# Spectral-diffusion plus layer-norm kernel: rescheduled TensorE transposes, redistributed residual subtraction, and a reworked tail with reused buffers and a fused epsilon

A Trainium2 kernel in raw Bass, reviewed for correctness before it was run.

## The reference

~~~python
import numpy as np
import jax
import jax.numpy as jnp
def _softmax(x, axis=-1):
    return jax.nn.softmax(x, axis=axis)
def _gelu(x):
    return jax.nn.gelu(x, approximate=True)
def _silu(x):
    return jax.nn.silu(x)
def _sigmoid(x):
    return jax.nn.sigmoid(x)
def _layernorm(x, axis=-1, eps=1e-05):
    m = jnp.mean(x, axis=axis, keepdims=True)
    v = jnp.var(x, axis=axis, keepdims=True)
    return (x - m) / jnp.sqrt(v + eps)
def _scatter_add(tgt, idx, src, axis=0):
    return tgt.at[idx].add(src)
def _segment_sum(src, seg, n):
    return jax.ops.segment_sum(src, seg, n)
kernel_name = 'mk_adj_resnorm_d1_adj_r2_84101d'
def setup_inputs(seed: int=0):
    np.random.seed(seed)
    _w = jnp.asarray
    def _rec_inputs():
        import jax
        import jax.numpy as jnp
        _gk = jax.random.key(seed)
        x = -0.0005207 + 1.001 * jax.random.normal(jax.random.fold_in(_gk, 1), (4096, 128), jnp.float32)
        _a = jax.random.bernoulli(jax.random.fold_in(_gk, 2), 0.00195312, (4096, 4096))
        _a = jnp.logical_or(_a, jnp.swapaxes(_a, -1, -2))
        _a = jnp.logical_or(_a, jnp.eye(4096, dtype=bool))
        _af = _a.astype(jnp.float32)
        _af = _af * jax.random.uniform(jax.random.fold_in(_gk, 3), (4096, 4096), jnp.float32, 0.05, 5.41998)
        adj = _af
        return (x, adj)
    x, adj = _rec_inputs()
    def _L0_gnn_setup():
        import jax, jax.numpy as jnp
        import numpy as np
        N = 4096
        C = 128
        key = jax.random.key(seed)
        k1, k2, k3 = jax.random.split(key, 3)
        x = jax.random.normal(k1, (N, C), dtype=jnp.float32)
        evals = jax.random.uniform(k2, (N,), dtype=jnp.float32)
        evecs = jax.random.normal(k3, (N, N), dtype=jnp.float32)
        t = jnp.ones((1,), dtype=jnp.float32)
        return {'x': x, 'evals': evals, 'evecs': evecs, 't': t}
    _L0_gnn_all = _L0_gnn_setup()
    _L0_gnn_in = {k: v for k, v in _L0_gnn_all.items() if k in ('evals', 't')}
    del _L0_gnn_all
    return {'x': x, 'adj': adj, 'L0_gnn_evals': _L0_gnn_in['evals'], 'L0_gnn_t': _L0_gnn_in['t']}
def reference(x, adj, L0_gnn_evals, L0_gnn_t):
    import jax
    import jax.numpy as jnp
    def _L0_gnn_ref(x, evals, evecs, t):
        import jax, jax.numpy as jnp
        import numpy as np
        N = 4096
        C = 128
        t_eff = jnp.clip(t[0], 1e-08, None)
        x_spec = jnp.einsum('nk,nc->kc', evecs, x)
        coefs = jnp.exp(-evals * t_eff)[:, None]
        out = jnp.einsum('nk,kc->nc', evecs, coefs * x_spec)
        return out
    x = _layernorm(x + _L0_gnn_ref(x, L0_gnn_evals, adj, L0_gnn_t), axis=-1)
    return x
_drawn_inputs = setup_inputs
def setup_inputs(seed=0):
    import zlib
    import numpy as np
    out = dict(_drawn_inputs(seed))
    spreads = {}
    factors = {}
    for name, (base, spread) in spreads.items():
        noise = np.random.default_rng([zlib.crc32(name.encode()), seed]).standard_normal(out[name].shape)
        drawn = base * np.exp(spread * noise) if base else spread * noise
        out[name] = jnp.asarray(drawn.astype(out[name].dtype))
    for name, factor in factors.items():
        out[name] = (out[name] * factor).astype(out[name].dtype)
    return out
~~~

## The kernel before

This version passed the check below.

~~~python
from contextlib import ExitStack
import concourse.bass as bass
from concourse import mybir
F32 = mybir.dt.float32
F32R = mybir.dt.float32r
ACT = mybir.ActivationFunctionType
ALU = mybir.AluOpType
P = 128
SQ = 32
N = 4096
C = 128
KB = 512
JT = KB // P
PAIR = 2 * P
GROUP = 2 * PAIR
BLOCKS = N // KB
GROUPS = N // GROUP
QUARTERS = GROUPS // 2
RAW = 4
ROW_SLOTS = 4
V_COLS = 448
EPS = 1e-5
T_MIN = 1e-8
ODD_AT = [2, 4, 6, 7]
LAST_ORDER = [0, 2, 1, 4, 3, 6, 5, 7]
def build(nc, x, adj, evals, t, out):
    ctx = ExitStack()
    with ctx:
        def sb(name, shape, dt=F32):
            return ctx.enter_context(nc.sbuf_tensor(name, shape, dt))
        def pb(name, shape):
            return ctx.enter_context(nc.psum_tensor(name, shape, F32))
        def sem(name):
            return ctx.enter_context(nc.semaphore(name))
        raw = sb("raw", [P, RAW, 2 * KB])
        a_hi = sb("a_hi", [P, 2, 2 * KB], F32R)
        a_lo = sb("a_lo", [P, 2, 2 * KB], F32R)
        x_hi = sb("x_hi", [P, N // P * C], F32R)
        x_lo = sb("x_lo", [P, N // P * C], F32R)
        at_hi = sb("at_hi", [P, JT, QUARTERS * GROUP], F32R)
        at_lo = sb("at_lo", [P, JT, QUARTERS * GROUP], F32R)
        b_raw = sb("b_raw", [P, 2, 2 * KB])
        b_sq = sb("b_sq", [P, 2, JT, PAIR])
        bt_hi = sb("bt_hi", [P, JT, GROUP], F32R)
        bt_lo = sb("bt_lo", [P, JT, GROUP], F32R)
        bt_hi_pairs = bt_hi[:].rearrange("p (i j) n -> p i (j n)", i=2)
        bt_lo_pairs = bt_lo[:].rearrange("p (i j) n -> p i (j n)", i=2)
        xspec = sb("xspec", [P, KB])
        y_full = xspec[:].rearrange("p (j c) -> p j c", c=C)
        y_hi = sb("y_hi", [P, JT, C], F32R)
        y_lo = sb("y_lo", [P, JT, C], F32R)
        outT = sb("outT", [P, N])
        ident = sb("ident", [P, P])
        coef = sb("coef", [P, N // P])
        t_col = sb("t_col", [P, 1])
        neg_t = sb("neg_t", [P, 1])
        stat6 = sb("stat6", [P, 4, 6])
        mean_var = sb("mean_var", [P, 2, 4, 2])
        var_eps = sb("var_eps", [P, 2, 4])
        std = sb("std", [P, 2, 4])
        rstd = sb("rstd", [P, 2, 4])
        shift = sb("shift", [P, 2, 4])
        ps_spec = pb("ps_spec", [P, KB])
        ps_y = pb("ps_y", [P, JT, C])
        ps_t = pb("ps_t", [P, 2, JT, PAIR])
        ps_out = pb("ps_out", [P, 2, GROUP])
        identity_zeroed = sem("identity_zeroed")
        identity_ready = sem("identity_ready")
        evals_loaded = sem("evals_loaded")
        t_loaded = sem("t_loaded")
        neg_t_ready = sem("neg_t_ready")
        coef_ready = sem("coef_ready")
        x_loaded = [sem(f"x_loaded{n}") for n in range(QUARTERS)]
        x_turned = sem("x_turned")
        x_hi_ready = sem("x_hi_ready")
        x_lo_ready = sem("x_lo_ready")
        raw_loaded = [sem(f"raw_loaded{i}") for i in range(RAW)]
        hi_ready = sem("hi_ready")
        lo_v_ready = sem("lo_v_ready")
        lo_g_ready = sem("lo_g_ready")
        spec_done = sem("spec_done")
        turned = [sem(f"turned{k}") for k in range(2)]
        at_hi_ready = sem("at_hi_ready")
        at_lo_ready = sem("at_lo_ready")
        b_loaded = [sem(f"b_loaded{k}") for k in range(2)]
        c_loaded = [sem(f"c_loaded{k}") for k in range(2)]
        b_turned = sem("b_turned")
        bt_hi_ready = sem("bt_hi_ready")
        bt_lo_ready = [sem(f"bt_lo_ready{k}") for k in range(2)]
        xspec_ready = sem("xspec_ready")
        xspec_turned = sem("xspec_turned")
        y_full_ready = sem("y_full_ready")
        y_hi_ready = sem("y_hi_ready")
        y_ready = sem("y_ready")
        group_done = sem("group_done")
        group_added = sem("group_added")
        rows_turned = sem("rows_turned")
        stats_ready = sem("stats_ready")
        mean_ready = sem("mean_ready")
        var_ready = sem("var_ready")
        std_ready = sem("std_ready")
        rstd_ready = sem("rstd_ready")
        norm_ready = sem("norm_ready")
        normed = sem("normed")
        stored = [sem(f"stored{n}") for n in range(ROW_SLOTS)]
        adj_pairs = adj.rearrange("(r t p) k -> r p t k", t=2, p=P)
        adj_strips = adj.rearrange("(r s n) k -> r n s k", s=PAIR // SQ, n=SQ)
        x_quarters = x.rearrange("(g m p) c -> g p m c", g=QUARTERS, p=P)
        out_groups = out.rearrange("(g m p) c -> g p m c", m=GROUP // P, p=P)
        XQ = N // QUARTERS // P * C
        x_stage = [b_raw[:, 0], b_raw[:, 1],
                   b_sq[:, 0].rearrange("p j n -> p (j n)"), b_sq[:, 1].rearrange("p j n -> p (j n)")]
        def k_tiles(cols):
            return cols.rearrange("p (k j) -> p j k", j=JT)
        def final_bank(g):
            return ps_t[:, (g // 2) % 2, 2 * (g % 2):2 * (g % 2) + 2, :].rearrange("p j n -> p (j n)")
        def rows(s):
            return raw[:, 2 + s // 2 % 2, (s % 2) * GROUP:(s % 2 + 1) * GROUP]
        def a_slot(i, first):
            i = i % 4 if first else i % 2
            if i < 2:
                return a_hi[:, i], a_lo[:, i]
            return bt_hi_pairs[:, i - 2], bt_lo_pairs[:, i - 2]
        def strips_slot(o, k):
            return (raw if o % 2 else b_raw)[:, k]
        def odd_parts(o):
            if o % 2 == 0:
                return bt_hi[:], bt_lo[:]
            return tuple(m[:].rearrange("p i (j n) -> p (i j) n", n=GROUP) for m in (a_hi, a_lo))
        def over_blocks(eng, begin, quarter, unroll=False):
            def one(b, first, last):
                begin(b, first)
                if unroll:
                    for q in range(QUARTERS - 1):
                        quarter(b, q, first, last, False)
                else:
                    with eng.Fori(0, QUARTERS - 1) as q:
                        quarter(b, q, first, last, False)
                quarter(b, QUARTERS - 1, first, last, True)
            one(0, True, False)
            with eng.Fori(1, BLOCKS - 1) as b:
                one(b, False, False)
            one(BLOCKS - 1, False, True)
        block = ctx.enter_context(nc.Block())
        @block.sync
        def _(sp):
            def load_pair(i, b, q):
                sp.dma_start(raw[:, i].rearrange("p (t k) -> p t k", t=2),
                             adj_pairs[bass.ds(q * 4 + i, 1), :, :, bass.ds(b * KB, KB)]
                             .rearrange("r p t k -> p (r t) k")).then_inc(raw_loaded[i], 16)
            def load_strips(k, b, q, slot=None, loaded=b_loaded):
                slot = b_raw[:, k] if slot is None else slot
                strips = adj_strips[bass.ds(q * 4 + 2 + k, 1), :, :, bass.ds(b * KB, KB)]
                for a in range(P // SQ):
                    src = strips[:, :, :, a * P:(a + 1) * P]
                    sp.dma_start(slot[a * SQ:(a + 1) * SQ].rearrange("n (s c) -> n s c", c=P),
                                 src.rearrange("r n s c -> n (r s) c")).then_inc(loaded[k], 16)
            def load_quarter(u, strips=True):
                for i in range(RAW):
                    if i < 2 and strips:
                        sp.wait_ge(b_turned, u * 2 + (i - 9))
                        load_strips(i, u // QUARTERS - 1, u % QUARTERS)
                    sp.wait_ge(lo_v_ready, u * 4 + (i - 3))
                    sp.wait_ge(lo_g_ready, u * 4 + (i - 3))
                    if i < 2:
                        sp.wait_ge(turned[i], u)
                    load_pair(i, u // QUARTERS, u % QUARTERS)
            def load_x(n):
                sp.dma_start(x_stage[n].rearrange("p (m c) -> p m c", c=C), x_quarters[n])\
                    .then_inc(x_loaded[n], 16)
            for i in range(RAW):
                load_pair(i, 0, 0)
                if i == 0:
                    load_x(0)
            load_x(1)
            load_quarter(1, strips=False)
            load_x(2)
            load_x(3)
            load_quarter(2, strips=False)
            load_quarter(3, strips=False)
            sp.wait_ge(x_lo_ready, QUARTERS // 2)
            sp.wait_ge(x_turned, GROUPS // 2)
            for k in range(2):
                load_strips(k, 0, 0)
            for i in range(RAW):
                if i < 2:
                    sp.wait_ge(turned[i], QUARTERS)
                sp.wait_ge(lo_v_ready, 4 * QUARTERS + i - 3)
                sp.wait_ge(lo_g_ready, 4 * QUARTERS + i - 3)
                load_pair(i, 1, 0)
            with sp.Fori(QUARTERS + 1, BLOCKS * QUARTERS) as u:
                load_quarter(u)
            last = BLOCKS * QUARTERS
            for o in range(QUARTERS):
                for k in range(2):
                    if o == 1:
                        sp.wait_ge(lo_v_ready, last * 4 + (k - 3))
                        sp.wait_ge(lo_g_ready, last * 4 + (k - 3))
                        sp.wait_ge(turned[k], last)
                    else:
                        before = last + o - (1 if o == 0 else 2)
                        sp.wait_ge(b_turned, (before - QUARTERS) * 2 + k + 1)
                    load_strips(k, BLOCKS - 1, o, strips_slot(o, k), c_loaded if o % 2 else b_loaded)
            for s in range(GROUPS):
                sp.wait_ge(normed, s + 1)
                sp.dma_start(out_groups[LAST_ORDER[s]], rows(s).rearrange("p (m c) -> p m c", c=C))\
                    .then_inc(stored[s % ROW_SLOTS], 16)
            for n in range(ROW_SLOTS):
                sp.wait_ge(stored[n], 16 * GROUPS // ROW_SLOTS)
        @block.scalar
        def _(act):
            act.dma_start(coef[:].rearrange("p (b j) -> p b j", j=JT),
                          evals.rearrange("(b p j) -> p b j", p=P, j=JT)).then_inc(evals_loaded, 16)
            act.dma_start(t_col[:], t.rearrange("(a b) -> a b", a=1).to_broadcast([P, 1])).then_inc(t_loaded, 16)
            def round_pair(i, first):
                nc.scalar.activation(a_slot(i, first)[0], raw[:, i % RAW], ACT.Copy).then_inc(hi_ready, 1)
            for i in range(2):
                act.wait_ge(raw_loaded[i], 16)
                round_pair(i, True)
            act.wait_ge(evals_loaded, 16)
            act.wait_ge(neg_t_ready, 1)
            nc.scalar.activation(coef[:], coef[:], ACT.Exp, scale=neg_t[:]).then_inc(coef_ready, 1)
            def split_strips(b, q, k):
                act.wait_ge(b_turned, b * 8 + q * 2 + (k - 7))
                if k == 0:
                    act.wait_ge(group_added, b * GROUPS + q * 2)
                nc.scalar.activation(bt_hi[:, :, k * PAIR:(k + 1) * PAIR], b_sq[:, k], ACT.Copy)\
                    .then_inc(bt_hi_ready, 1)
            def quarter(b, q, first, last, end):
                def round_ahead(i):
                    act.wait_ge(raw_loaded[(i + 2) % RAW], (b * QUARTERS + q + (i + 2) // RAW + 1) * 16)
                    if not first:
                        act.wait_ge(spec_done, b * 16 + q * 4 + (i + 1))
                    elif q * 4 + i >= 2:
                        act.wait_ge(spec_done, q * 4 + i - 1)
                    round_pair(i + 2, first)
                for i in range(4):
                    if i < 2 and not first:
                        split_strips(b, q, i)
                    if i >= 2:
                        act.wait_ge(turned[i - 2], b * QUARTERS + q + 1)
                        if i == 2 and not first:
                            act.wait_ge(group_done, (b - 1) * GROUPS + q * 2 + 1)
                        nc.scalar.activation(at_hi[:, :, bass.ds(q * GROUP + (i - 2) * PAIR, PAIR)],
                                             ps_t[:, i - 2], ACT.Copy).then_inc(at_hi_ready, 1)
                    if end and i == 3:
                        act.wait_ge(spec_done, b * 16 + 16)
                        nc.scalar.activation(xspec[:], ps_spec[:], ACT.Copy).then_inc(xspec_ready, 1)
                    if not (last and end and i >= 2):
                        round_ahead(i)
                    if first and i < 2:
                        g = 2 * q + i
                        act.wait_ge(x_turned, g + 1)
                        nc.scalar.activation(outT[:, g * GROUP:(g + 1) * GROUP], ps_out[:, i], ACT.Copy)\
                            .then_inc(group_added, 1)
            for q in range(QUARTERS):
                quarter(0, q, True, False, q == QUARTERS - 1)
            with act.Fori(1, BLOCKS - 1) as b:
                with act.Fori(0, QUARTERS - 1) as q:
                    quarter(b, q, False, False, False)
                quarter(b, QUARTERS - 1, False, False, True)
            with act.Fori(0, QUARTERS - 1) as q:
                quarter(BLOCKS - 1, q, False, True, False)
            quarter(BLOCKS - 1, QUARTERS - 1, False, True, True)
            def odd_hi(o):
                if o == 0:
                    act.wait_ge(group_done, (BLOCKS - 1) * GROUPS)
                elif o >= 2:
                    act.wait_ge(group_done, (BLOCKS - 1) * GROUPS + ODD_AT[o - 2] + 1)
                for k in range(2):
                    act.wait_ge(b_turned, (BLOCKS - 1) * 8 + o * 2 + k + 1)
                    nc.scalar.activation(odd_parts(o)[0][:, :, k * PAIR:(k + 1) * PAIR], b_sq[:, k], ACT.Copy)\
                        .then_inc(bt_hi_ready, 1)
            def normalise(s):
                act.wait_ge(norm_ready, s + 1)
                if s >= ROW_SLOTS:
                    act.wait_ge(stored[s % ROW_SLOTS], 16 * (s // ROW_SLOTS))
                for m in range(4):
                    row = nc.scalar.activation(rows(s)[:, m * C:(m + 1) * C], final_bank(s)[:, m * C:(m + 1) * C],
                                               ACT.Identity, bias=shift[:, s % 2, m:m + 1],
                                               scale=rstd[:, s % 2, m:m + 1])
                row.then_inc(normed, 1)
            odd_hi(0)
            odd_hi(1)
            for s in range(GROUPS):
                act.wait_ge(var_ready, s + 1)
                nc.scalar.activation(std[:, s % 2], var_eps[:, s % 2], ACT.Sqrt).then_inc(std_ready, 1)
                normalise(s)
                if s in (1, 3):
                    odd_hi(2 + s // 2)
        @block.gpsimd
        def _(pool):
            nc.gpsimd.memset(ident[:], 0.0).then_inc(identity_zeroed, 1)
            pool.wait_ge(identity_zeroed, 1)
            nc.gpsimd.affine_select(out=ident[:], in_=ident[:], compare_op=ALU.not_equal, fill=1.0, base=0,
                                    pattern=[[-1, P]], channel_multiplier=1).then_inc(identity_ready, 1)
            def low_part(i, first):
                hi, lo = a_slot(i, first)
                nc.gpsimd.tensor_tensor(lo[:, V_COLS:], raw[:, i % RAW, V_COLS:], hi[:, V_COLS:].bitcast(F32),
                                        ALU.subtract).then_inc(lo_g_ready, 1)
            def low_x(n):
                pool.wait_ge(x_hi_ready, n + 1)
                cols = slice(n * XQ, (n + 1) * XQ)
                nc.gpsimd.tensor_tensor(x_lo[:, cols], x_stage[n], x_hi[:, cols].bitcast(F32), ALU.subtract)\
                    .then_inc(x_lo_ready, 1)
            pool.wait_ge(hi_ready, 1)
            low_part(0, True)
            low_x(0)
            pool.wait_ge(hi_ready, 2)
            low_part(1, True)
            def quarter(b, q, first, last, end):
                for i in range(2 if last and end else 4):
                    pool.wait_ge(hi_ready, b * 16 + q * 4 + (i + 3))
                    low_part(i + 2, first)
                    if first and i == 1 and not end:
                        low_x(q + 1)
            for q in range(QUARTERS):
                quarter(0, q, True, False, q == QUARTERS - 1)
            with pool.Fori(1, BLOCKS - 1) as b:
                with pool.Fori(0, QUARTERS) as q:
                    quarter(b, q, False, False, False)
            for q in range(QUARTERS):
                quarter(BLOCKS - 1, q, False, True, q == QUARTERS - 1)
            for o in range(QUARTERS):
                pool.wait_ge(bt_hi_ready, (BLOCKS - 1) * 8 + o * 2 + 1)
                hi, lo = odd_parts(o)
                nc.gpsimd.tensor_tensor(lo[:, :, :PAIR], b_sq[:, 0], hi[:, :, :PAIR].bitcast(F32),
                                        ALU.subtract).then_inc(bt_lo_ready[0], 1)
        @block.vector
        def _(dve):
            def low_part(i, first):
                hi, lo = a_slot(i, first)
                nc.vector.tensor_tensor(lo[:, :V_COLS], raw[:, i % RAW, :V_COLS], hi[:, :V_COLS].bitcast(F32),
                                        ALU.subtract).then_inc(lo_v_ready, 1)
            def round_x(n):
                dve.wait_ge(x_loaded[n], 16)
                nc.vector.tensor_copy(x_hi[:, n * XQ:(n + 1) * XQ], x_stage[n]).then_inc(x_hi_ready, 1)
            dve.wait_ge(t_loaded, 16)
            nc.vector.tensor_scalar(neg_t[:], t_col[:], T_MIN, -1.0, ALU.max, ALU.mult).then_inc(neg_t_ready, 1)
            round_x(0)
            dve.wait_ge(hi_ready, 1)
            low_part(0, True)
            dve.wait_ge(hi_ready, 2)
            low_part(1, True)
            dve.wait_ge(coef_ready, 1)
            def make_y(b):
                dve.wait_ge(xspec_turned, b)
                scale = coef[:, bass.ds((b - 1) * JT, JT)].unsqueeze(2).to_broadcast([P, JT, C])
                nc.vector.tensor_tensor(y_full, ps_y[:], scale, ALU.mult).then_inc(y_full_ready, 1)
            def split_y(b):
                dve.wait_ge(y_full_ready, b)
                nc.vector.tensor_copy(y_hi[:], y_full).then_inc(y_hi_ready, 1)
                dve.wait_ge(y_hi_ready, b)
                nc.vector.tensor_tensor(y_lo[:], y_full, y_hi[:].bitcast(F32), ALU.subtract).then_inc(y_ready, 1)
            def add_group(b, g, bank):
                dve.wait_ge(group_done, (b - 1) * GROUPS + g + 1)
                dve.wait_ge(group_added, b * GROUPS + g - (GROUPS - 1))
                sums = outT[:, bass.ds(g * GROUP, GROUP)]
                nc.vector.tensor_tensor(sums, sums, ps_out[:, bank], ALU.add).then_inc(group_added, 1)
            def turn_strips(b, q, k, begins=False):
                dve.wait_ge(b_loaded[k], (b * 4 + q - 3) * (16 * P // SQ))
                if begins:
                    dve.wait_ge(x_lo_ready, QUARTERS)
                    dve.wait_ge(x_turned, GROUPS)
                else:
                    dve.wait_ge(bt_lo_ready[k], b * 4 + q - 4)
                nc.vector.transpose(b_sq[:, k].rearrange("p j (s n) -> p s j n", n=SQ),
                                    b_raw[:, k].rearrange("p (s n j) -> p s j n", j=JT, n=SQ))\
                    .then_inc(b_turned, 1)
            def begin(b, first):
                if not first:
                    split_y(b)
            def quarter(b, q, first, last, end):
                def low_ahead(i):
                    dve.wait_ge(hi_ready, b * 16 + q * 4 + (i + 3))
                    low_part(i + 2, first)
                for i in range(4):
                    if i < 2 and not first:
                        dve.wait_ge(bt_hi_ready, b * 8 + q * 2 + (i - 7))
                        cols = slice(i * PAIR, (i + 1) * PAIR)
                        nc.vector.tensor_tensor(bt_lo[:, :, cols], b_sq[:, i], bt_hi[:, :, cols].bitcast(F32),
                                                ALU.subtract).then_inc(bt_lo_ready[i], 1)
                    if i == 2 and not first:
                        add_group(b, q * 2, 0)
                    if i >= 2:
                        dve.wait_ge(at_hi_ready, b * 8 + q * 2 + (i - 1))
                        cols = bass.ds(q * GROUP + (i - 2) * PAIR, PAIR)
                        nc.vector.tensor_tensor(at_lo[:, :, cols], ps_t[:, i - 2], at_hi[:, :, cols].bitcast(F32),
                                                ALU.subtract).then_inc(at_lo_ready, 1)
                    if end and i == 3:
                        turn_strips(b, q + 1, 1, begins=first)
                        if not first:
                            add_group(b, q * 2 + 1, 1)
                        make_y(b + 1)
                        if not last:
                            low_ahead(i)
                        continue
                    if not (last and end and i >= 2):
                        low_ahead(i)
                    if first and i == 1 and not end:
                        round_x(q + 1)
                    if i >= 2 and not (first and not end):
                        turn_strips(b, q + 1, i - 2, begins=first)
                    if i == 3 and not first:
                        add_group(b, q * 2 + 1, 1)
            for q in range(QUARTERS):
                quarter(0, q, True, False, q == QUARTERS - 1)
            with dve.Fori(1, BLOCKS - 1) as b:
                begin(b, False)
                with dve.Fori(0, QUARTERS - 1) as q:
                    quarter(b, q, False, False, False)
                quarter(b, QUARTERS - 1, False, False, True)
            begin(BLOCKS - 1, False)
            with dve.Fori(0, QUARTERS - 1) as q:
                quarter(BLOCKS - 1, q, False, True, False)
            quarter(BLOCKS - 1, QUARTERS - 1, False, True, True)
            split_y(BLOCKS)
            def turn_odd(o):
                for k in range(2):
                    dve.wait_ge((c_loaded if o % 2 else b_loaded)[k],
                                (o // 2 + 1 if o % 2 else (BLOCKS - 1) * 4 + o // 2 + 1) * (16 * P // SQ))
                    dve.wait_ge(bt_lo_ready[k], (BLOCKS - 1) * 4 + o)
                    nc.vector.transpose(b_sq[:, k].rearrange("p j (s n) -> p s j n", n=SQ),
                                        strips_slot(o, k).rearrange("p (s n j) -> p s j n", j=JT, n=SQ))\
                        .then_inc(b_turned, 1)
            def odd_lo(o):
                dve.wait_ge(bt_hi_ready, (BLOCKS - 1) * 8 + o * 2 + 2)
                hi, lo = odd_parts(o)
                nc.vector.tensor_tensor(lo[:, :, PAIR:], b_sq[:, 1], hi[:, :, PAIR:].bitcast(F32),
                                        ALU.subtract).then_inc(bt_lo_ready[1], 1)
            def add_last(s):
                dve.wait_ge(group_done, (BLOCKS - 1) * GROUPS + s + 1)
                dve.wait_ge(group_added, BLOCKS * GROUPS)
                g = LAST_ORDER[s]
                sums = outT[:, g * GROUP:(g + 1) * GROUP]
                nc.vector.tensor_tensor(sums, sums, ps_out[:, s % 2], ALU.add).then_inc(group_added, 1)
            def row_stats(g):
                dve.wait_ge(rows_turned, g + 1)
                if g >= 1:
                    dve.wait_ge(mean_ready, g)
                for m in range(4):
                    s = nc.vector.bn_stats(stat6[:, m, :], final_bank(g)[:, m * C:(m + 1) * C])
                s.then_inc(stats_ready, 1)
            def row_mean_var(g):
                dve.wait_ge(stats_ready, g + 1)
                for m in range(4):
                    s = nc.vector.bn_aggr(mean_var[:, g % 2, m, :], stat6[:, m, :])
                s.then_inc(mean_ready, 1)
            def row_var_eps(g):
                dve.wait_ge(mean_ready, g + 1)
                nc.vector.tensor_scalar_add(var_eps[:, g % 2], mean_var[:, g % 2, :, 1], EPS).then_inc(var_ready, 1)
            def row_rstd(g):
                dve.wait_ge(std_ready, g + 1)
                if g >= 2:
                    dve.wait_ge(normed, g - 1)
                nc.vector.reciprocal(rstd[:, g % 2], std[:, g % 2]).then_inc(rstd_ready, 1)
            def row_shift(g):
                dve.wait_ge(rstd_ready, g + 1)
                nc.vector.scalar_tensor_tensor(out=shift[:, g % 2], in0=mean_var[:, g % 2, :, 0], scalar=-1.0,
                                               in1=rstd[:, g % 2], op0=ALU.mult, op1=ALU.mult)\
                    .then_inc(norm_ready, 1)
            odd_lo(0)
            for s in range(GROUPS + 1):
                if s < GROUPS:
                    add_last(s)
                if s >= 1:
                    row_stats(s - 1)
                if s >= 2:
                    row_rstd(s - 2)
                if s >= 1:
                    row_mean_var(s - 1)
                if s >= 2:
                    row_shift(s - 2)
                if s >= 1:
                    row_var_eps(s - 1)
                if s in (0, 2, 4):
                    turn_odd(s // 2 + 1)
                if s in (1, 3, 5):
                    odd_lo(s // 2 + 1)
            row_rstd(GROUPS - 1)
            row_shift(GROUPS - 1)
        @block.tensor
        def _(pe):
            pe.wait_ge(identity_ready, 1)
            def turn_pair(i):
                for n in range(2):
                    tile = k_tiles(raw[:, i, n * KB:(n + 1) * KB])
                    for j in range(JT):
                        last = nc.tensor.transpose(ps_t[:, i, j, n * P:(n + 1) * P], tile[:, j], ident[:])
                last.then_inc(turned[i], 1)
            def spectrum(b, q, i):
                count = b * 16 + q * 4 + (i + 1)
                if isinstance(b, int) and b == 0:
                    pe.wait_ge(x_lo_ready, q + 1)
                pe.wait_ge(lo_v_ready, count)
                pe.wait_ge(lo_g_ready, count)
                hi, lo = a_slot(i, isinstance(b, int) and b == 0)
                for n in range(2):
                    tile = slice((q * 8 + i * 2 + n) * P, (q * 8 + i * 2 + n + 1) * P)
                    cols = slice(n * KB, (n + 1) * KB)
                    opens = q == 0 and i == 0 and n == 0
                    closes = q == QUARTERS - 1 and i == 3 and n == 1
                    nc.tensor.matmul(ps_spec[:], x_hi[:, tile], hi[:, cols], start=opens, stop=False)
                    nc.tensor.matmul(ps_spec[:], x_hi[:, tile], lo[:, cols], start=False, stop=False)
                    last = nc.tensor.matmul(ps_spec[:], x_lo[:, tile], hi[:, cols], start=False, stop=closes)
                last.then_inc(spec_done, 1)
            def synthesis_half(b, q, h, step=None):
                odd, half = h // 2, h % 2
                step = q * 2 + odd if step is None else step
                bank = step % 2
                if half == 0:
                    pe.wait_ge(group_added, b * GROUPS + step - 1)
                    pe.wait_ge(y_hi_ready, b)
                    if odd:
                        for k in range(2):
                            pe.wait_ge(bt_lo_ready[k], b * 4 + q - 3)
                    else:
                        pe.wait_ge(at_lo_ready, b * 8 + q * 2 - 6)
                if odd:
                    hi, lo = odd_parts(q if isinstance(b, int) and b == BLOCKS else 0)
                else:
                    hi, lo = (m[:, :, q * GROUP:(q + 1) * GROUP] for m in (at_hi, at_lo))
                js = range(2 * half, 2 * half + 2)
                for j in js:
                    nc.tensor.matmul(ps_out[:, bank], y_hi[:, j], hi[:, j], start=j == 0, stop=False)
                    nc.tensor.matmul(ps_out[:, bank], y_hi[:, j], lo[:, j], start=False, stop=False)
                if half == 0:
                    pe.wait_ge(y_ready, b)
                for j in js:
                    product = nc.tensor.matmul(ps_out[:, bank], y_lo[:, j], hi[:, j], start=False,
                                               stop=j == JT - 1)
                if half == 1:
                    product.then_inc(group_done, 1)
            def turn_spectrum(b):
                pe.wait_ge(xspec_ready, b)
                for j in range(JT):
                    last = nc.tensor.transpose(ps_y[:, j], k_tiles(xspec[:])[:, j], ident[:])
                last.then_inc(xspec_turned, 1)
            def turn_x(n):
                if n:
                    pe.wait_ge(group_added, 2 * n)
                for k in range(2):
                    for m in range(4):
                        lo = (k * 4 + m) * C
                        last = nc.tensor.transpose(ps_out[:, k, m * P:(m + 1) * P], x_stage[n][:, lo:lo + C],
                                                   ident[:])
                    last.then_inc(x_turned, 1)
            for i in range(2):
                pe.wait_ge(raw_loaded[i], 16)
                turn_pair(i)
            def begin(b, first):
                if not first:
                    turn_spectrum(b)
            def quarter(b, q, first, last, end):
                for i in range(4):
                    spectrum(b, q, i)
                    if first and i == 0:
                        pe.wait_ge(x_loaded[q], 16)
                        turn_x(q)
                    if not first:
                        for h in ([i] if q or i > 1 else [[], [0, 1]][i]):
                            synthesis_half(b, q, h)
                    if i >= 2 and not (last and end):
                        pe.wait_ge(raw_loaded[i - 2], (b * QUARTERS + q + 2) * 16)
                        pe.wait_ge(at_lo_ready, b * 8 + q * 2 + (i - 1))
                        turn_pair(i - 2)
            over_blocks(pe, begin, quarter, unroll=True)
            turn_spectrum(BLOCKS)
            def turn_rows(s):
                pe.wait_ge(group_added, BLOCKS * GROUPS + s + 1)
                if s >= 4:
                    pe.wait_ge(normed, s - 3)
                for m in range(4):
                    lo = LAST_ORDER[s] * GROUP + m * P
                    last = nc.tensor.transpose(final_bank(s)[:, m * P:(m + 1) * P], outT[:, lo:lo + P], ident[:])
                last.then_inc(rows_turned, 1)
            for s in range(GROUPS):
                g = LAST_ORDER[s]
                for half in range(2):
                    synthesis_half(BLOCKS, g // 2, 2 * (g % 2) + half, step=s)
                if s >= 1:
                    turn_rows(s - 1)
            turn_rows(GROUPS - 1)
_INS = ["x", "adj", "L0_gnn_evals", "L0_gnn_t"]
def kernel(**inputs):
    import numpy as np
    import concourse.bacc as bacc
    from concourse.bass_utils import run_bass_kernel_spmd
    nc = bacc.Bacc("TRN2", target_bir_lowering=False, num_devices=1)
    arrays, args = {}, []
    for name in _INS:
        a = np.ascontiguousarray(inputs[name])
        arrays[f"in_{name}"] = a
        args.append(nc.dram_tensor(f"in_{name}", a.shape, mybir.dt.from_np(a.dtype), kind="ExternalInput").ap())
    result = nc.dram_tensor("out_0", (N, C), F32, kind="ExternalOutput").ap()
    build(nc, *args, result)
    return run_bass_kernel_spmd(nc, [arrays], core_ids=[0]).results[0]["out_0"]
~~~

## The change

The version shortens stalls at block boundaries and in the closing sequence. TensorE turns slot 0 at the end of a quarter and slot 1 early in the next one. The low half of `x` moves from GpSimd to VectorE, and `make_y` moves to the start of the next block. In the tail, odd groups 2 and 3 reuse spent quarters of `at_hi`/`at_lo`, GpSimd takes both halves of groups 1 and 2, and epsilon becomes the bias of the `Sqrt` activation, so `var_eps` disappears.

~~~diff
--- before.py
+++ after.py
@@ -20,10 +20,10 @@
 ROW_SLOTS = 4
 V_COLS = 448
 EPS = 1e-5
 T_MIN = 1e-8
-ODD_AT = [2, 4, 6, 7]
 LAST_ORDER = [0, 2, 1, 4, 3, 6, 5, 7]
+GPSIMD_LO = [1, 2]
 def build(nc, x, adj, evals, t, out):
     ctx = ExitStack()
     with ctx:
         def sb(name, shape, dt=F32):
@@ -53,11 +53,11 @@
         ident = sb("ident", [P, P])
         coef = sb("coef", [P, N // P])
         t_col = sb("t_col", [P, 1])
         neg_t = sb("neg_t", [P, 1])
+        eps_col = sb("eps_col", [P, 1])
         stat6 = sb("stat6", [P, 4, 6])
         mean_var = sb("mean_var", [P, 2, 4, 2])
-        var_eps = sb("var_eps", [P, 2, 4])
         std = sb("std", [P, 2, 4])
         rstd = sb("rstd", [P, 2, 4])
         shift = sb("shift", [P, 2, 4])
         ps_spec = pb("ps_spec", [P, KB])
@@ -69,8 +69,9 @@
         evals_loaded = sem("evals_loaded")
         t_loaded = sem("t_loaded")
         neg_t_ready = sem("neg_t_ready")
         coef_ready = sem("coef_ready")
+        eps_ready = sem("eps_ready")
         x_loaded = [sem(f"x_loaded{n}") for n in range(QUARTERS)]
         x_turned = sem("x_turned")
         x_hi_ready = sem("x_hi_ready")
         x_lo_ready = sem("x_lo_ready")
@@ -96,9 +97,8 @@
         group_added = sem("group_added")
         rows_turned = sem("rows_turned")
         stats_ready = sem("stats_ready")
         mean_ready = sem("mean_ready")
-        var_ready = sem("var_ready")
         std_ready = sem("std_ready")
         rstd_ready = sem("rstd_ready")
         norm_ready = sem("norm_ready")
         normed = sem("normed")
@@ -123,25 +123,13 @@
             return bt_hi_pairs[:, i - 2], bt_lo_pairs[:, i - 2]
         def strips_slot(o, k):
             return (raw if o % 2 else b_raw)[:, k]
         def odd_parts(o):
-            if o % 2 == 0:
+            if o == 0:
                 return bt_hi[:], bt_lo[:]
-            return tuple(m[:].rearrange("p i (j n) -> p (i j) n", n=GROUP) for m in (a_hi, a_lo))
-        def over_blocks(eng, begin, quarter, unroll=False):
-            def one(b, first, last):
-                begin(b, first)
-                if unroll:
-                    for q in range(QUARTERS - 1):
-                        quarter(b, q, first, last, False)
-                else:
-                    with eng.Fori(0, QUARTERS - 1) as q:
-                        quarter(b, q, first, last, False)
-                quarter(b, QUARTERS - 1, first, last, True)
-            one(0, True, False)
-            with eng.Fori(1, BLOCKS - 1) as b:
-                one(b, False, False)
-            one(BLOCKS - 1, False, True)
+            if o == 1:
+                return tuple(m[:].rearrange("p i (j n) -> p (i j) n", n=GROUP) for m in (a_hi, a_lo))
+            return tuple(m[:, :, (o - 2) * GROUP:(o - 1) * GROUP] for m in (at_hi, at_lo))
         block = ctx.enter_context(nc.Block())
         @block.sync
         def _(sp):
             def load_pair(i, b, q):
@@ -236,23 +224,24 @@
                     round_pair(i + 2, first)
                 for i in range(4):
                     if i < 2 and not first:
                         split_strips(b, q, i)
-                    if i >= 2:
-                        act.wait_ge(turned[i - 2], b * QUARTERS + q + 1)
-                        if i == 2 and not first:
+                    k = i if first else i - 2
+                    if k in (0, 1):
+                        act.wait_ge(turned[k], b * QUARTERS + q + 1)
+                        if k == 0 and not first:
                             act.wait_ge(group_done, (b - 1) * GROUPS + q * 2 + 1)
-                        nc.scalar.activation(at_hi[:, :, bass.ds(q * GROUP + (i - 2) * PAIR, PAIR)],
-                                             ps_t[:, i - 2], ACT.Copy).then_inc(at_hi_ready, 1)
+                        nc.scalar.activation(at_hi[:, :, bass.ds(q * GROUP + k * PAIR, PAIR)], ps_t[:, k],
+                                             ACT.Copy).then_inc(at_hi_ready, 1)
                     if end and i == 3:
                         act.wait_ge(spec_done, b * 16 + 16)
                         nc.scalar.activation(xspec[:], ps_spec[:], ACT.Copy).then_inc(xspec_ready, 1)
                     if not (last and end and i >= 2):
                         round_ahead(i)
-                    if first and i < 2:
-                        g = 2 * q + i
+                    if first and i in (1, 2):
+                        g = 2 * q + i - 1
                         act.wait_ge(x_turned, g + 1)
-                        nc.scalar.activation(outT[:, g * GROUP:(g + 1) * GROUP], ps_out[:, i], ACT.Copy)\
+                        nc.scalar.activation(outT[:, g * GROUP:(g + 1) * GROUP], ps_out[:, i - 1], ACT.Copy)\
                             .then_inc(group_added, 1)
             for q in range(QUARTERS):
                 quarter(0, q, True, False, q == QUARTERS - 1)
             with act.Fori(1, BLOCKS - 1) as b:
@@ -262,12 +251,10 @@
             with act.Fori(0, QUARTERS - 1) as q:
                 quarter(BLOCKS - 1, q, False, True, False)
             quarter(BLOCKS - 1, QUARTERS - 1, False, True, True)
             def odd_hi(o):
-                if o == 0:
-                    act.wait_ge(group_done, (BLOCKS - 1) * GROUPS)
-                elif o >= 2:
-                    act.wait_ge(group_done, (BLOCKS - 1) * GROUPS + ODD_AT[o - 2] + 1)
+                if o != 1:
+                    act.wait_ge(group_done, (BLOCKS - 1) * GROUPS + [0, None, 1, 2][o])
                 for k in range(2):
                     act.wait_ge(b_turned, (BLOCKS - 1) * 8 + o * 2 + k + 1)
                     nc.scalar.activation(odd_parts(o)[0][:, :, k * PAIR:(k + 1) * PAIR], b_sq[:, k], ACT.Copy)\
                         .then_inc(bt_hi_ready, 1)
@@ -281,14 +268,16 @@
                                                scale=rstd[:, s % 2, m:m + 1])
                 row.then_inc(normed, 1)
             odd_hi(0)
             odd_hi(1)
+            act.wait_ge(eps_ready, 1)
             for s in range(GROUPS):
-                act.wait_ge(var_ready, s + 1)
-                nc.scalar.activation(std[:, s % 2], var_eps[:, s % 2], ACT.Sqrt).then_inc(std_ready, 1)
+                act.wait_ge(mean_ready, s + 1)
+                nc.scalar.activation(std[:, s % 2], mean_var[:, s % 2, :, 1], ACT.Sqrt, bias=eps_col[:])\
+                    .then_inc(std_ready, 1)
                 normalise(s)
-                if s in (1, 3):
-                    odd_hi(2 + s // 2)
+                if s < 2:
+                    odd_hi(2 + s)
         @block.gpsimd
         def _(pool):
             nc.gpsimd.memset(ident[:], 0.0).then_inc(identity_zeroed, 1)
             pool.wait_ge(identity_zeroed, 1)
@@ -297,36 +286,30 @@
             def low_part(i, first):
                 hi, lo = a_slot(i, first)
                 nc.gpsimd.tensor_tensor(lo[:, V_COLS:], raw[:, i % RAW, V_COLS:], hi[:, V_COLS:].bitcast(F32),
                                         ALU.subtract).then_inc(lo_g_ready, 1)
-            def low_x(n):
-                pool.wait_ge(x_hi_ready, n + 1)
-                cols = slice(n * XQ, (n + 1) * XQ)
-                nc.gpsimd.tensor_tensor(x_lo[:, cols], x_stage[n], x_hi[:, cols].bitcast(F32), ALU.subtract)\
-                    .then_inc(x_lo_ready, 1)
             pool.wait_ge(hi_ready, 1)
             low_part(0, True)
-            low_x(0)
             pool.wait_ge(hi_ready, 2)
             low_part(1, True)
             def quarter(b, q, first, last, end):
                 for i in range(2 if last and end else 4):
                     pool.wait_ge(hi_ready, b * 16 + q * 4 + (i + 3))
                     low_part(i + 2, first)
-                    if first and i == 1 and not end:
-                        low_x(q + 1)
             for q in range(QUARTERS):
                 quarter(0, q, True, False, q == QUARTERS - 1)
             with pool.Fori(1, BLOCKS - 1) as b:
                 with pool.Fori(0, QUARTERS) as q:
                     quarter(b, q, False, False, False)
             for q in range(QUARTERS):
                 quarter(BLOCKS - 1, q, False, True, q == QUARTERS - 1)
             for o in range(QUARTERS):
-                pool.wait_ge(bt_hi_ready, (BLOCKS - 1) * 8 + o * 2 + 1)
                 hi, lo = odd_parts(o)
-                nc.gpsimd.tensor_tensor(lo[:, :, :PAIR], b_sq[:, 0], hi[:, :, :PAIR].bitcast(F32),
-                                        ALU.subtract).then_inc(bt_lo_ready[0], 1)
+                for k in range(2 if o in GPSIMD_LO else 1):
+                    pool.wait_ge(bt_hi_ready, (BLOCKS - 1) * 8 + o * 2 + k + 1)
+                    cols = slice(k * PAIR, (k + 1) * PAIR)
+                    nc.gpsimd.tensor_tensor(lo[:, :, cols], b_sq[:, k], hi[:, :, cols].bitcast(F32),
+                                            ALU.subtract).then_inc(bt_lo_ready[k], 1)
         @block.vector
         def _(dve):
             def low_part(i, first):
                 hi, lo = a_slot(i, first)
@@ -334,13 +317,20 @@
                                         ALU.subtract).then_inc(lo_v_ready, 1)
             def round_x(n):
                 dve.wait_ge(x_loaded[n], 16)
                 nc.vector.tensor_copy(x_hi[:, n * XQ:(n + 1) * XQ], x_stage[n]).then_inc(x_hi_ready, 1)
-            dve.wait_ge(t_loaded, 16)
-            nc.vector.tensor_scalar(neg_t[:], t_col[:], T_MIN, -1.0, ALU.max, ALU.mult).then_inc(neg_t_ready, 1)
+            def low_x(n):
+                dve.wait_ge(x_hi_ready, n + 1)
+                cols = slice(n * XQ, (n + 1) * XQ)
+                nc.vector.tensor_tensor(x_lo[:, cols], x_stage[n], x_hi[:, cols].bitcast(F32), ALU.subtract)\
+                    .then_inc(x_lo_ready, 1)
+            nc.vector.memset(eps_col[:], EPS).then_inc(eps_ready, 1)
             round_x(0)
             dve.wait_ge(hi_ready, 1)
             low_part(0, True)
+            low_x(0)
+            dve.wait_ge(t_loaded, 16)
+            nc.vector.tensor_scalar(neg_t[:], t_col[:], T_MIN, -1.0, ALU.max, ALU.mult).then_inc(neg_t_ready, 1)
             dve.wait_ge(hi_ready, 2)
             low_part(1, True)
             dve.wait_ge(coef_ready, 1)
             def make_y(b):
@@ -368,8 +358,9 @@
                                     b_raw[:, k].rearrange("p (s n j) -> p s j n", j=JT, n=SQ))\
                     .then_inc(b_turned, 1)
             def begin(b, first):
                 if not first:
+                    make_y(b)
                     split_y(b)
             def quarter(b, q, first, last, end):
                 def low_ahead(i):
                     dve.wait_ge(hi_ready, b * 16 + q * 4 + (i + 3))
@@ -381,25 +372,27 @@
                         nc.vector.tensor_tensor(bt_lo[:, :, cols], b_sq[:, i], bt_hi[:, :, cols].bitcast(F32),
                                                 ALU.subtract).then_inc(bt_lo_ready[i], 1)
                     if i == 2 and not first:
                         add_group(b, q * 2, 0)
-                    if i >= 2:
-                        dve.wait_ge(at_hi_ready, b * 8 + q * 2 + (i - 1))
-                        cols = bass.ds(q * GROUP + (i - 2) * PAIR, PAIR)
-                        nc.vector.tensor_tensor(at_lo[:, :, cols], ps_t[:, i - 2], at_hi[:, :, cols].bitcast(F32),
+                    k = i if first else i - 2
+                    if k in (0, 1):
+                        dve.wait_ge(at_hi_ready, b * 8 + q * 2 + (k + 1))
+                        cols = bass.ds(q * GROUP + k * PAIR, PAIR)
+                        nc.vector.tensor_tensor(at_lo[:, :, cols], ps_t[:, k], at_hi[:, :, cols].bitcast(F32),
                                                 ALU.subtract).then_inc(at_lo_ready, 1)
                     if end and i == 3:
                         turn_strips(b, q + 1, 1, begins=first)
                         if not first:
                             add_group(b, q * 2 + 1, 1)
-                        make_y(b + 1)
                         if not last:
                             low_ahead(i)
                         continue
                     if not (last and end and i >= 2):
                         low_ahead(i)
                     if first and i == 1 and not end:
                         round_x(q + 1)
+                    if first and i == 2 and not end:
+                        low_x(q + 1)
                     if i >= 2 and not (first and not end):
                         turn_strips(b, q + 1, i - 2, begins=first)
                     if i == 3 and not first:
                         add_group(b, q * 2 + 1, 1)
@@ -413,8 +406,9 @@
             begin(BLOCKS - 1, False)
             with dve.Fori(0, QUARTERS - 1) as q:
                 quarter(BLOCKS - 1, q, False, True, False)
             quarter(BLOCKS - 1, QUARTERS - 1, False, True, True)
+            make_y(BLOCKS)
             split_y(BLOCKS)
             def turn_odd(o):
                 for k in range(2):
                     dve.wait_ge((c_loaded if o % 2 else b_loaded)[k],
@@ -423,8 +417,10 @@
                     nc.vector.transpose(b_sq[:, k].rearrange("p j (s n) -> p s j n", n=SQ),
                                         strips_slot(o, k).rearrange("p (s n j) -> p s j n", j=JT, n=SQ))\
                         .then_inc(b_turned, 1)
             def odd_lo(o):
+                if o in GPSIMD_LO:
+                    return
                 dve.wait_ge(bt_hi_ready, (BLOCKS - 1) * 8 + o * 2 + 2)
                 hi, lo = odd_parts(o)
                 nc.vector.tensor_tensor(lo[:, :, PAIR:], b_sq[:, 1], hi[:, :, PAIR:].bitcast(F32),
                                         ALU.subtract).then_inc(bt_lo_ready[1], 1)
@@ -445,11 +441,8 @@
                 dve.wait_ge(stats_ready, g + 1)
                 for m in range(4):
                     s = nc.vector.bn_aggr(mean_var[:, g % 2, m, :], stat6[:, m, :])
                 s.then_inc(mean_ready, 1)
-            def row_var_eps(g):
-                dve.wait_ge(mean_ready, g + 1)
-                nc.vector.tensor_scalar_add(var_eps[:, g % 2], mean_var[:, g % 2, :, 1], EPS).then_inc(var_ready, 1)
             def row_rstd(g):
                 dve.wait_ge(std_ready, g + 1)
                 if g >= 2:
                     dve.wait_ge(normed, g - 1)
@@ -470,14 +463,12 @@
                 if s >= 1:
                     row_mean_var(s - 1)
                 if s >= 2:
                     row_shift(s - 2)
-                if s >= 1:
-                    row_var_eps(s - 1)
-                if s in (0, 2, 4):
-                    turn_odd(s // 2 + 1)
-                if s in (1, 3, 5):
-                    odd_lo(s // 2 + 1)
+                if s in (0, 1, 3):
+                    turn_odd({0: 1, 1: 2, 3: 3}[s])
+                if s == 4:
+                    odd_lo(3)
             row_rstd(GROUPS - 1)
             row_shift(GROUPS - 1)
         @block.tensor
         def _(pe):
@@ -544,28 +535,42 @@
                         lo = (k * 4 + m) * C
                         last = nc.tensor.transpose(ps_out[:, k, m * P:(m + 1) * P], x_stage[n][:, lo:lo + C],
                                                    ident[:])
                     last.then_inc(x_turned, 1)
-            for i in range(2):
-                pe.wait_ge(raw_loaded[i], 16)
-                turn_pair(i)
-            def begin(b, first):
-                if not first:
-                    turn_spectrum(b)
+            pe.wait_ge(raw_loaded[0], 16)
+            turn_pair(0)
             def quarter(b, q, first, last, end):
                 for i in range(4):
-                    spectrum(b, q, i)
+                    if i == 0 and q > 0:
+                        spectrum(b, q, i)
+                    if i == 0:
+                        pe.wait_ge(raw_loaded[1], (b * QUARTERS + q + 1) * 16)
+                        if not (first and q == 0):
+                            pe.wait_ge(at_lo_ready, b * 8 + q * 2)
+                        turn_pair(1)
+                    if i == 0 and q == 0:
+                        if not first:
+                            turn_spectrum(b)
+                        spectrum(b, q, i)
+                    if i > 0:
+                        spectrum(b, q, i)
                     if first and i == 0:
                         pe.wait_ge(x_loaded[q], 16)
                         turn_x(q)
                     if not first:
                         for h in ([i] if q or i > 1 else [[], [0, 1]][i]):
                             synthesis_half(b, q, h)
-                    if i >= 2 and not (last and end):
-                        pe.wait_ge(raw_loaded[i - 2], (b * QUARTERS + q + 2) * 16)
-                        pe.wait_ge(at_lo_ready, b * 8 + q * 2 + (i - 1))
-                        turn_pair(i - 2)
-            over_blocks(pe, begin, quarter, unroll=True)
+                    if i == 3 and not (last and end):
+                        pe.wait_ge(raw_loaded[0], (b * QUARTERS + q + 2) * 16)
+                        pe.wait_ge(at_lo_ready, b * 8 + q * 2 + 1)
+                        turn_pair(0)
+            for q in range(QUARTERS):
+                quarter(0, q, True, False, q == QUARTERS - 1)
+            with pe.Fori(1, BLOCKS - 1) as b:
+                for q in range(QUARTERS):
+                    quarter(b, q, False, False, q == QUARTERS - 1)
+            for q in range(QUARTERS):
+                quarter(BLOCKS - 1, q, False, True, q == QUARTERS - 1)
             turn_spectrum(BLOCKS)
             def turn_rows(s):
                 pe.wait_ge(group_added, BLOCKS * GROUPS + s + 1)
                 if s >= 4:
~~~

## The check

The check is the build for the chip, then a run in the instruction-level simulator with its race detector on. The run must end, and the outputs must be finite and agree with the reference within bounds. The ways it can end:

A. it passes
B. a data race: two accesses to the same memory (SBUF, PSUM or DRAM) that nothing orders, a PSUM bank conflict among them
C. a semaphore race: a wait that different increments can meet, or an increment or clear that is not ordered with a wait and can change what the wait sees
D. deadlock or hang: instructions wait on each other for ever, whether the build finds the cycle, the simulator stops, or the run times out
E. NaN or inf turns up in an output or on the way
F. wrong values: finite, but they differ from the reference by more than the check allows
G. a read of memory that was never written or still holds another tile's data, or an access out of bounds
H. the build refuses the kernel: no space, an operand or instruction that the hardware rules do not allow, or a check of the builder such as low-precision accumulation
I. the chip stops the program with an error

## The review, before the run

Unit u below means b*4+q.

**Transpose schedule, `ps_t` and `raw`.** `turn_pair(1)` of unit u waits `at_lo_ready` >= `b * 8 + q * 2` = 2u, so both reads of `ps_t[:, 1]` from unit u-1 are over. `turn_pair(0)` for unit u+1 waits 2u+1, the k=0 subtraction of unit u. Each k is two whole banks, so reading one while writing the other is clean. `raw_loaded[1]` >= (u+1)*16 and `raw_loaded[0]` >= (u+2)*16 match the loads. SP reloads only after `turned[i]` >= u. The last quarter skips `turn_pair(0)`, so each `turned[k]` ends at 32, as SP's o=1 load requires.

**Block boundary.** At q=0 the order is `turn_pair(1)`, `turn_spectrum(b)`, `spectrum(b, 0, 0)`. The wait on `xspec_ready` therefore still precedes the `start=True` write to `ps_spec`. `make_y(b)` waits `xspec_turned` >= b before overwriting `xspec` storage. ScalarE's next `xspec` write follows spec_done >= 16b+16, which TensorE reaches only after waiting `y_ready` >= b. `y_hi` is rewritten after `add_group(.., 7)` has seen the old readers finish. `turn_pair(1)` needs nothing from the delayed `make_y`, so there is no cycle.

**Block 0.** `low_x(q+1)` at i=2 precedes `spectrum(0, q+1, 0)`, which waits `x_lo_ready` >= q+2. `load_x(1)` has no wait. `load_x(2)` needs `lo_v_ready` >= 4, which VectorE gives at (0,0), i=1. `turn_x(q)` waits group_added >= 2q. The copies at i=1,2 use `ps_out[:, i - 1]` with g = 2q+i-1, the right bank. `outT` group 7 is copied before `xspec`, so ScalarE's eight `group_added` increments precede VectorE's first. Strips replace staged `x` only after `x_lo_ready` and `x_turned`.

**Reused `at` quarters: the least trusted place.** `LAST_ORDER` starts 0, 2, so step 0 reads `at` quarter 0 and step 1 reads quarter 1. `odd_hi(2)` overwrites quarter 0 after group_done >= 57, and `odd_hi(3)` overwrites quarter 1 after 58. The low-half writers follow through `bt_hi_ready`. Steps 3 and 5 read quarters 2 and 3, which stay untouched. `a_hi` for o=1 follows spec_done >= 128.

**`bt_lo_ready[1]` with two incrementing engines.** The count is 28 after block 7. VectorE makes 29 (o=0), GpSimd 30 and 31 (o=1,2), VectorE 32 (o=3). GpSimd's 30 needs bt_hi >= 60, hence b_turned 60 from `turn_odd(1)`, which waited for 29. VectorE's 32 needs bt_hi >= 64, hence `turn_odd(3)`, which waited for 31. The order is forced, and TensorE's 29+q waits match.

**Tail liveness.** `turn_odd(2)` at s=1 needs both o=1 low halves, fed by `odd_hi(1)` before any normalising. `normalise(0)` needs `row_shift(0)` at s=2, where `add_last(2)` needs only o=0. `odd_hi(2)` then releases `turn_odd(3)` at s=3. `row_shift(1)` comes before that, so `normalise(1)` and `odd_hi(3)` proceed. `odd_lo(3)` at s=4 finds bt_hi at 64, before step 7. Stores release rows at s>=4 as before.

**Fused epsilon.** ScalarE waits `mean_ready` >= s+1 and reads `mean_var[:, s % 2, :, 1]`. VectorE overwrites that half at s+2, after `row_rstd(s)` waited `std_ready`. Without `row_var_eps`, `row_shift` is still ordered after `bn_aggr` through `mean_ready`, `Sqrt`, `std_ready`. That also covers group 7, where no later `row_stats` exists. Under the Trainium skill's ScalarE page an activation applies func(scale*in+bias) with a [128,1] bias, so this is sqrt(var+eps). `eps_col` is guarded by `eps_ready`.

**Build.** `ODD_AT`, `over_blocks`, `var_ready` and `var_eps` have no users left. One semaphore and one small tile replace another. GpSimd touches no PSUM, and SBUF input pairs start at partition 0. The arithmetic is otherwise the same split and accumulation.

Chances: A 90, B 3, C 1, D 3, E 0.5, F 1, G 0.5, H 0.8, I 0.2.

Forecast: A

## The result

The version passed the check.

## Why

Only two runs are shown: the earlier version and this one, and both passed. No variant with a line left out is shown, so the orderings below come from the code. Every slip named here is not run.

**`ps_t` slot 1.** With u = b*4+q, `turn_pair(1)` is preceded by `pe.wait_ge(at_lo_ready, b * 8 + q * 2)`, which is 2u. That count comes after VectorE's k=1 subtraction of unit u-1, which itself follows ScalarE's read through `at_hi_ready`.
- From unit 5 on, a threshold of 2u-1 would let TensorE write two banks that may still be being read. Before that, the `lo_v_ready` counts that block 0's `spectrum` waits for already cover the k=1 subtraction.
- From block 1 on, 2u+1 would hang. In code order TensorE's wait comes before that unit's even synthesis. The k=0 subtraction needs `at_hi`, and ScalarE's copy waits `group_done` for exactly that synthesis.

**Block boundary.** `turn_spectrum(b)` stands before `spectrum(b, 0, 0)`. Its wait on `xspec_ready` therefore precedes the `start=True` matmul into `ps_spec`. Swapping the two would let that matmul overwrite `ps_spec` while ScalarE may still be copying the previous sum.

Moving `make_y(b)` into `begin` closes no loop. Everything `turn_pair(1)` waits for at q=0 is produced earlier: count 8b of `at_lo_ready` is posted in the previous block's last quarter, before `begin` on VectorE.

**Reused `at` quarters.** `group_done` stands at 56 after block 7. `odd_hi(2)` waits for 57, the step that reads quarter 0. `odd_hi(3)` waits for 58, the step for group 2, which reads quarter 1.

This match of count to quarter depends on `LAST_ORDER = [0, 2, 1, 4, 3, 6, 5, 7]`. In natural order step 1 would be group 1, and 58 by itself would not cover quarter 1. In this code both waits are also implied by others: `odd_hi(2)` follows `normalise(0)`, which needs `row_shift(0)`, and VectorE issues that after `add_last(2)` has waited for `group_done` 59. `odd_hi(3)` stands in the same way behind `add_last(3)` and 60.

**`bt_lo_ready[1]` from two engines.** The counts are 28 after block 7, then 29 (VectorE), 30 and 31 (GpSimd), and 32 (VectorE). Each change of engine goes through `turn_odd`, whose wait is `(BLOCKS - 1) * 4 + o`. GpSimd's 30 needs `bt_hi_ready` 60, hence `b_turned` 60, posted by a transpose that waited for 29. VectorE's 32 needs the third odd transpose, which waited for 31. Without the wait for 31, `b_sq` could be overwritten while still being read and increments 31 and 32 would lose their order.

**Fused epsilon.** ScalarE now waits `mean_ready` itself and reads column 1 of `mean_var`, the variance. `row_shift` stays ordered after `bn_aggr` through `mean_ready`, `Sqrt`, `std_ready` and `rstd_ready`. The wait on `eps_ready` names the bias dependency directly. `mean_ready` is posted by VectorE instructions that stand after the `memset` in its in-order queue, so that order is probably implied already.

**Block 0 copies.** The copies moved to i = 1 and 2, and both indices moved with them: `g = 2 * q + i - 1` and `ps_out[:, i - 1]`. Shifting only one would have paired a bank with the wrong group, and indexed past the two banks or past `outT`.

**Not settled.** One pass does not show which of these waits is essential and which is implied by others. It gives no error margin against the bound, and no timing.

## On a chip

The Trainium skill's PSUM page says that two engines on one bank and quadrant at the same time raise an error and can corrupt reads, so the `ps_t` and `ps_out` hand-overs must hold under real timing too. Its ScalarE page gives `Sqrt` a loose table budget. Nothing shown is a chip run, and whether the new schedule is faster is not run.

## The review in hindsight

The forecast was right. The deciding step was replacing trust in the tail's constants with counts: 57 and 58 were matched to `LAST_ORDER`, and 28 to 32 on `bt_lo_ready[1]` were traced through `turn_odd` across two engines. Naming the reused `at` quarters as the least trusted place was sound, since their counts depend on a list defined far from the wait, though the review did not note that `normalise` already orders those writes.

One real thin spot is the block boundary. "`turn_pair(1)` needs nothing from the delayed `make_y`, so there is no cycle" checks a single edge. The change also places VectorE's `low_ahead(3)` of the last quarter before `make_y`. That wait asks for `hi_ready` 16(b+1)+2, which ScalarE posts after its `xspec` copy and after `raw_loaded[1]` for the next unit. The load needs the `turn_pair(1)` of the unit before it, earlier low parts and, through SP's program order, earlier strip transposes or block 0's `x` counts, none of them behind that `make_y`. The conclusion stands, but the review left this path unwritten.

## What to carry to other kernels

When an instruction moves earlier on one engine, test its wait threshold in both directions: one lower may expose a buffer still being read, and one higher may wait on work that stands later on the same engine. When a spent buffer is reused, match the count to the actual step order, including any permutation list. When two engines increment one semaphore, follow each change of engine through a wait that forces the order. When a helper instruction is removed, find which remaining chain now carries the ordering its wait supplied.
